# A change to a kernel

A Trainium2 kernel in Tile for eight cores. Each change is traced through the code before it is run; then its result is given, and at the end why.

## The inputs

From the reference program:

~~~python
kernel_name = 'mk_conv_attn_hybrid_d2_conv_nchw128_6d66e5'
~~~

The reference program's inputs, by name, type and shape, before any split over the cores:

~~~text
x: bfloat16 [8, 128, 56, 56]
L0_conv_offset_w: bfloat16 [18, 128, 3, 3]
L0_conv_offset_b: bfloat16 [18]
L0_conv_conv_w: bfloat16 [128, 128, 3, 3]
L1_attn_Wq: bfloat16 [128, 128]
L1_attn_Wk: bfloat16 [128, 128]
L1_attn_Wv: bfloat16 [128, 128]
L1_ffn_gate_w: bfloat16 [64, 128]
L1_ffn_gate_b: bfloat16 [64]
L1_ffn_weight1: bfloat16 [64, 129, 512]
L1_ffn_weight2: bfloat16 [64, 513, 128]
~~~

## The kernel

This version passes the check below. Parts that the changes do not touch are left out, as marked.

~~~python
import numpy as np
import concourse.bass as bass
import concourse.tile as tile
from concourse import mybir
from concourse.libnrt import PhysicalAddress, get_dma_mask_from_physical, logical_to_physical_core_id
from concourse.kernels.custom_comms.mesh import tile_mesh_alltoall_device
F32 = mybir.dt.float32
BF16 = mybir.dt.bfloat16
FP16 = mybir.dt.float16
I32 = mybir.dt.int32
AF = mybir.ActivationFunctionType
ALU = mybir.AluOpType
AX = mybir.AxisListType
GROUPS = [list(range(8))]
H = W = 56
T = H * W
NT = 25
PENALTY = 2.0
MAGIC = 12582912.0
OFF_LIM = 1.999
SCORE_LIM = 60.0
CHUNKS = ((0, 4), (4, 14), (14, 26))
NP = 26 * 128
def input_shard_spec():
    eight = ("core_a", "core_b", "hbm")
    return {
        "x": (eight, None, None, None),
        "L1_ffn_weight1": (eight, None, None),
        "L1_ffn_weight2": (eight, None, None),
    }
def tok(i):
    return min(128, T - 128 * i)
def strip_rows(b):
    if b == 0:
        return 0, 8
    if b == 9:
        return 48, 8
    return 5 * b + 3, 5
def const_tables():
    base = np.zeros((128, 26, 18), np.float32)
    org = np.zeros((128, 26, 18), np.float32)
# ... lines 42 to 73 left out
    valid = np.zeros((16, NP), np.float32)
# ... lines 75 to 79 left out
    valid[9] = 1.0
# ... lines 81 to 87 left out
    mneg = np.where(qq < kk, -30000.0, 0.0).astype(np.float32)
    return dict(base=base, org=org, gm=gm, valid=valid, grp=grp, blockmask=blockmask,
                mneg=mneg, ident=np.eye(128, dtype=np.float32))
def kernel(tc, ins, outs):
# ... lines 92 to 96 left out
    with contextlib.ExitStack() as st:
        const = st.enter_context(tc.sbuf_pool(name="const", bufs=1))
        keep = st.enter_context(tc.sbuf_pool(name="keep", bufs=1))
        x_sb = keep.tile([128, T], BF16, name="x_sb")
# ... lines 101 to 103 left out
        identf = const.tile([128, 128], F32, name="identf")
        nc.sync.dma_start(out=identf[:], in_=tabs["ident"][:, :])
        grp = const.tile([128, 128], F32, name="grp")
        nc.sync.dma_start(out=grp[:], in_=tabs["grp"][:, :])
        ident = const.tile([128, 128], BF16, name="ident")
        nc.vector.tensor_copy(ident[:], identf[:])
        ident16 = const.tile([128, 128], FP16, name="ident16")
        nc.vector.tensor_copy(ident16[:], identf[:])
        ow = const.tile([18, 128, 9], BF16, name="ow")
        nc.scalar.dma_start(out=ow[:], in_=ins["L0_conv_offset_w"].rearrange("o c y x -> o c (y x)"))
        cw = const.tile([128, 128, 9], BF16, name="cw")
        nc.scalar.dma_start(out=cw[:], in_=ins["L0_conv_conv_w"].rearrange("o c y x -> o c (y x)"))
        base = const.tile([128, 26, 18], F32, name="base")
        nc.sync.dma_start(out=base[:], in_=tabs["base"][:, :, :])
        org = const.tile([128, 26, 18], F32, name="org")
        nc.sync.dma_start(out=org[:], in_=tabs["org"][:, :, :])
        gm = const.tile([128, 3, 121], FP16, name="gm")
        nc.gpsimd.dma_start(out=gm[:], in_=tabs["gm"][:, :, :])
        valid = const.tile([16, NP], BF16, name="valid")
        nc.gpsimd.dma_start(out=valid[:], in_=tabs["valid"][:, :])
        mneg = const.tile([128, 128], BF16, name="mneg")
        nc.gpsimd.dma_start(out=mneg[:], in_=tabs["mneg"][:, :])
        bmask = const.tile([9, 9, 18], F32, name="bmask")
        nc.sync.dma_start(out=bmask[:], in_=tabs["blockmask"][:, :, :])
        wq = const.tile([128, 128], BF16, name="wq")
        nc.sync.dma_start(out=wq[:], in_=ins["L1_attn_Wq"][:, :])
        wk = const.tile([128, 128], BF16, name="wk")
        nc.sync.dma_start(out=wk[:], in_=ins["L1_attn_Wk"][:, :])
        wv = const.tile([128, 128], BF16, name="wv")
        nc.sync.dma_start(out=wv[:], in_=ins["L1_attn_Wv"][:, :])
        gw = const.tile([64, 128], BF16, name="gw")
        nc.sync.dma_start(out=gw[:], in_=ins["L1_ffn_gate_w"][:, :])
        gb = const.tile([64, 1], BF16, name="gb")
        nc.sync.dma_start(out=gb[:], in_=ins["L1_ffn_gate_b"].rearrange("(e o) -> e o", o=1))
        bc32 = const.tile([16, 36], F32, name="bc32")
        nc.vector.memset(bc32[:], 0.0)
        ob = const.tile([16, 18], BF16, name="ob")
        nc.sync.dma_start(out=ob[9:10, :], in_=ins["L0_conv_offset_b"].rearrange("(o e) -> o e", o=1))
        w1 = const.tile([128, 8, 512], BF16, name="w1")
        nc.gpsimd.dma_start(out=w1[:], in_=ins["L1_ffn_weight1"][:, 0:128, :].rearrange("e d h -> d e h"))
        w2 = const.tile([128, 8, 4, 128], BF16, name="w2")
        for e in range(8):
            nc.gpsimd.dma_start(out=w2[:, e], in_=ins["L1_ffn_weight2"][e, 0:512, :].rearrange("(k p) o -> p k o", p=128))
        b1r = const.tile([32, 128], BF16, name="b1r")
        for e in range(8):
            nc.gpsimd.dma_start(out=b1r[4 * e:4 * e + 4, :], in_=ins["L1_ffn_weight1"][e, 128, :].rearrange("(k p) -> k p", p=128))
        b2r = const.tile([8, 128], BF16, name="b2r")
        nc.gpsimd.dma_start(out=b2r[:], in_=ins["L1_ffn_weight2"][:, 512, :])
        gbf = const.tile([64, 1], F32, name="gbf")
        nc.vector.tensor_copy(gbf[:], gb[:])
        onesc = const.tile([128, 1], BF16, name="onesc")
        nc.vector.memset(onesc[:], 1.0)
        epsc = const.tile([128, 1], F32, name="epsc")
        nc.vector.memset(epsc[:], 1e-5)
        woT = const.tile([128, 9, 18], F32, name="woT")
        cwT = const.tile([128, 9, 128], BF16, name="cwT")
        amat = const.tile([128, 128], BF16, name="amat")
        wvx = const.tile([128, 129], BF16, name="wvx")
        gwT = const.tile([128, 64], BF16, name="gwT")
        b1T = const.tile([128, 32], F32, name="b1T")
        b2T = const.tile([128, 8], F32, name="b2T")
        wsp = const.tile([128, 9, 36], BF16, name="wsp")
        bcs = const.tile([16, 36], BF16, name="bcs")
        flagv = keep.tile([128, 4], F32, name="flagv")
        nc.vector.memset(flagv[:], 0.0)
        t1 = keep.tile([128, NT, 128], F32, name="t1")
        that = keep.tile([128, NT, 129], BF16, name="that")
        nc.gpsimd.memset(that[:, :, 128:129], 1.0)
        thatT = keep.tile([128, T], BF16, name="thatT")
        qT = keep.tile([128, T], BF16, name="qT")
        with contextlib.ExitStack() as cs:
            cp = cs.enter_context(tc.sbuf_pool(name="cp", bufs=1))
            cw2 = cs.enter_context(tc.sbuf_pool(name="cw2", bufs=2))
            tmp = cs.enter_context(tc.sbuf_pool(name="tmp", bufs=1))
            st_p = cs.enter_context(tc.sbuf_pool(name="stp", bufs=3))
            ps_sg = cs.enter_context(tc.psum_pool(name="ps_sg", bufs=1))
            ps_sm = cs.enter_context(tc.psum_pool(name="ps_sm", bufs=3))
            ps_mi = cs.enter_context(tc.psum_pool(name="ps_mi", bufs=2))
            xpad = cp.tile([128, 3472], BF16, name="xpad")
            nc.gpsimd.memset(xpad[:], 0.0)
            nc.gpsimd.tensor_copy(xpad[:, 0:3364].rearrange("c (h w) -> c h w", h=58)[:, 1:57, 1:57], x_sb.rearrange("c (h w) -> c h w", h=56))
            stats = cp.tile([128, 7, 6], F32, name="stats")
            for i in range(7):
                nc.vector.bn_stats(stats[:, i, :], x_sb[:, 448 * i:448 * (i + 1)])
            mv = cp.tile([128, 2], F32, name="mv")
            nc.vector.bn_aggr(mv[:], stats[:])
            ex = cp.tile([128, 2], F32, name="ex")
            nc.vector.tensor_copy(ex[:, 0:1], mv[:, 0:1])
            nc.vector.scalar_tensor_tensor(ex[:, 1:2], mv[:, 0:1], mv[:, 0:1], mv[:, 1:2], ALU.mult, ALU.add)
            pg = ps_mi.tile([128, 512], F32, name="mi")
            nc.tensor.matmul(pg[:, 0:2], grp[:], ex[:])
            gst = cp.tile([128, 6], F32, name="gst")
            nc.vector.tensor_copy(gst[:, 0:2], pg[:, 0:2])
            nc.vector.scalar_tensor_tensor(gst[:, 2:3], gst[:, 0:1], gst[:, 0:1], gst[:, 1:2], ALU.mult, ALU.subtract)
            nc.scalar.activation(gst[:, 3:4], gst[:, 2:3], AF.Ln, bias=epsc[:], scale=-1.0)
            nc.scalar.activation(gst[:, 4:5], gst[:, 3:4], AF.Exp, scale=-0.5)
            rstd = gst[:, 4:5]
            nc.vector.scalar_tensor_tensor(gst[:, 5:6], gst[:, 0:1], -1.0, rstd, ALU.mult, ALU.mult)
            xh = cp.tile([128, 10, 56, 11], BF16, name="xh")
            xim = x_sb.rearrange("c (h w) -> c h w", h=56)
            for bx in range(10):
                nc.vector.tensor_scalar(xh[:, bx], xim[:, :, 5 * bx:5 * bx + 11], rstd, gst[:, 5:6], ALU.mult, ALU.add)
            po = ps_mi.tile([128, 1024], BF16, name="mi")
            for n in range(9):
                nc.tensor.transpose(po[:, 18 * n:18 * n + 18], ow[:, :, n], ident[0:18, 0:18])
            nc.vector.tensor_copy(woT.rearrange("c n o -> c (n o)"), po[:, 0:162])
            for h in range(2):
                nn = range(0, 5) if h == 0 else range(5, 9)
                pc = ps_mi.tile([128, 1024], BF16, name="mi")
                for i, n in enumerate(nn):
                    nc.tensor.transpose(pc[:, 128 * i:128 * i + 128], cw[:, :, n], ident[:])
                nc.scalar.copy(cwT[:, nn[0]:nn[-1] + 1, :].rearrange("c n o -> c (n o)"), pc[:, 0:128 * len(nn)])
            wr = cp.tile([128, 9, 18], F32, name="wr")
# ... lines 217 to 219 left out
            mb = cp.tile([128, 9], F32, name="mb")
            nc.vector.tensor_copy(mb[:], gst[:, 0:1].to_broadcast([128, 9]))
            pb = ps_mi.tile([128, 512], F32, name="mi")
            nc.tensor.matmul(pb[0:9, 0:162], mb[:], wr.rearrange("c n o -> c (n o)"))
            bt = cp.tile([9, 9, 18], F32, name="bt")
            nc.vector.tensor_mul(bt.rearrange("a n o -> a (n o)"), pb[0:9, 0:162], bmask.rearrange("a n o -> a (n o)"))
            bs = cp.tile([9, 18], F32, name="bs")
            nc.vector.tensor_reduce(bs[:], bt.rearrange("a n o -> a o n"), axis=AX.X, op=ALU.add)
            nc.vector.tensor_scalar(bc32[0:9, 0:18], bs[:], -1.0, None, ALU.mult)
            nc.vector.tensor_copy(bcs[0:16, :], bc32[:])
            nc.vector.tensor_sub(bc32[0:9, 18:36], bc32[0:9, 0:18], bcs[0:9, 0:18])
            nc.vector.tensor_copy(bcs[0:9, 18:36], bc32[0:9, 18:36])
            nc.sync.dma_start(out=bcs[9:10, 0:18], in_=ob[9:10, :])
            pa = ps_mi.tile([128, 512], F32, name="mi")
            nc.tensor.matmul(pa[:, 0:128], wq[:], wk[:])
            nc.scalar.activation(amat[:], pa[:, 0:128], AF.Copy, scale=float(128 ** -0.5))
            wvf = cp.tile([128, 1], F32, name="wvf")
            nc.vector.tensor_copy(wvf[:], wv[:, 0:1])
            wvd = cp.tile([128, 128], BF16, name="wvd")
            nc.vector.memset(wvd[:], 0.0)
            nc.vector.tensor_scalar(wvd[:, 0:127], wv[:, 1:128], wvf[:], None, ALU.subtract)
            pv = ps_mi.tile([128, 1024], BF16, name="mi")
            nc.tensor.transpose(pv[:, 0:128], wvd[:], ident[:])
            nc.tensor.transpose(pv[:, 128:192], gw[:], ident[0:64, 0:64])
            nc.tensor.transpose(pv[:, 192:224], b1r[:], ident[0:32, 0:32])
            nc.tensor.transpose(pv[:, 224:232], b2r[:], ident[0:8, 0:8])
            nc.scalar.copy(wvx[:, 0:128], pv[:, 0:128])
            nc.scalar.copy(wvx[:, 128:129], ident[:, 127:128])
            nc.scalar.copy(gwT[:], pv[:, 128:192])
            nc.scalar.copy(b1T[:], pv[:, 192:224])
            nc.scalar.copy(b2T[:], pv[:, 224:232])
            xw_p = cs.enter_context(tc.sbuf_pool(name="xw_p", bufs=4))
            xws = {}
            def windows(b):
                xw = xw_p.tile([128, 10, 128], BF16, name="xw")
                xws[b] = xw
                for half in range(2):
                    pw = ps_mi.tile([128, 1024], BF16, name="mi")
                    for i in range(5):
                        bx = 5 * half + i
                        nc.tensor.transpose(pw[0:121, 128 * i:128 * i + 128], xh[:, bx, 5 * b:5 * b + 11, :].rearrange("c h w -> c (h w)"), ident[:])
                    k = 5 * half
                    dst = xw[0:121, k:k + 5, :].rearrange("p k c -> p (k c)")
                    if half:
                        nc.scalar.copy(dst, pw[0:121, 0:640])
                    else:
                        nc.vector.tensor_copy(dst, pw[0:121, 0:640])
            ft = cp.tile([128, NP], FP16, name="ft")
            def features(a, b):
                n_t = b - a
                po = ps_mi.tile([128, 512], F32, name="mi")
# ... lines 271 to 277 left out
                def tl(name, k, dt=F32):
                    full = tmp.tile([128, 12, k], dt, name=name)
                    return full[:, 0:n_t, :]
# ... lines 281 to 289 left out
                Q, FR, AB = tl("Q", 18), tl("FR", 18), tl("AB", 18)
# ... lines 291 to 294 left out
                A, B = AB[:, :, 0:9], AB[:, :, 9:18]
                F = tmp.tile([128, 12, 96], FP16, name="F")
                nc.gpsimd.memset(F[:], 0.0)
                Fv = F[:, 0:n_t, :].rearrange("p t (g r) -> p t g r", g=3)[:, :, :, 0:27].rearrange("p t g (j k) -> p t g j k", j=3)
                def row(k):
                    return Fv[:, :, :, :, k]
                def v4(ap):
                    return ap.rearrange("p t (g j) -> p t g j", g=3)
                z, om = tl("z", 9), tl("om", 18)
# ... lines 304 to 341 left out
                for t0 in range(a, b, 4):
                    k = min(4, b - t0)
                    pt = ps_mi.tile([128, 1024], FP16, name="mi")
# ... lines 345 to 347 left out
            xo = cp.tile([128, 9, T], BF16, name="xo")
            xov = xo.rearrange("c n (h w) -> c n h w", h=56)
            evk = [0]
            def evac(dst, src, relu=False):
                evk[0] += 1
                if evk[0] % 9 < 5:
                    if relu:
                        nc.scalar.activation(dst, src, AF.Relu)
                    else:
                        nc.scalar.copy(dst, src)
                else:
                    if relu:
                        nc.vector.tensor_scalar(dst, src, 0.0, None, ALU.max)
                    else:
                        nc.vector.tensor_copy(dst, src)
            def sample(b):
                r0, rn = strip_rows(b)
                ncol = rn * 56
                S = cw2.tile([128, 9, 448], BF16, name="S")
                Sv = S[0:121, :, 0:ncol].rearrange("s n (r w) -> s n r w", r=rn)
                for j in range(3):
                    sg = ps_sg.tile([128, 3, 512], F32, name="sg")
                    for g in range(3):
                        nc.tensor.matmul(sg[0:121, g, 0:ncol], gm[32 * g:32 * g + 27, j, :], ft[32 * g:32 * g + 27, r0 * 58:(r0 + rn) * 58].rearrange("k (r w) -> k r w", w=58)[:, :, 0:56])
                    evac(S[0:121, j:j + 7:3, 0:ncol], sg[0:121, :, 0:ncol], relu=True)
                def one(bx, cols, c0, n0, n1, dst):
                    nc.tensor.matmul(dst, xws[b][0:121, bx, :], Sv[:, n0:n1, :, c0:c0 + cols])
                def xdst(n0, n1, c0, cols):
                    return xov[:, n0:n1, r0:r0 + rn, c0:c0 + cols]
                for bx, c0 in ((0, 0), (9, 48)):
                    for n0, n1 in (((0, 9),) if rn == 5 else ((0, 5), (5, 9))):
                        p = ps_sm.tile([128, 512], F32, name="sm")
                        v = p[:, 0:(n1 - n0) * rn * 8].rearrange("c (n r w) -> c n r w", n=n1 - n0, r=rn)
                        one(bx, 8, c0, n0, n1, v)
                        evac(xdst(n0, n1, c0, 8), v)
                if rn == 5:
                    for bx in range(1, 9, 2):
                        p = ps_sm.tile([128, 512], F32, name="sm")
                        v = p[:, 0:450].rearrange("c (n r w) -> c n r w", n=9, r=5)
                        for i in range(2):
                            one(bx + i, 5, 5 * (bx + i) + 3, 0, 9, v[:, :, :, 5 * i:5 * i + 5])
                        evac(xdst(0, 9, 5 * bx + 3, 10), v)
                else:
                    for bx in range(1, 9):
                        p = ps_sm.tile([128, 512], F32, name="sm")
                        v = p[:, 0:360].rearrange("c (n r w) -> c n r w", n=9, r=8)
                        one(bx, 5, 5 * bx + 3, 0, 9, v)
                        evac(xdst(0, 9, 5 * bx + 3, 5), v)
            def project(i0, i1):
                p = ps_mi.tile([128, 512], F32, name="mi")
                n_full = sum(tok(i) for i in range(i0, i1))
                for i in range(i0, i1):
                    m = tok(i)
                    dst = p[0:m, 128 * (i - i0):128 * (i - i0) + 128]
                    for n in range(9):
                        nc.tensor.matmul(dst, xo[:, n, 128 * i:128 * i + m], cwT[:, n, :], start=(n == 0), stop=False)
                    nc.tensor.matmul(dst, x_sb[:, 128 * i:128 * i + m], ident[:], start=False, stop=True)
                pr = tok(i0)
                nc.scalar.copy(t1[0:pr, i0:i1, :].rearrange("p i c -> p (i c)"), p[0:pr, 0:128 * (i1 - i0)])
                layer_norm([t1[0:tok(i), i, :] for i in range(i0, i1)], [that[0:tok(i), i, 0:128] for i in range(i0, i1)], st_p)
                pt = ps_mi.tile([128, 1024], BF16, name="mi")
                for i in range(i0, i1):
                    m = tok(i)
                    nc.tensor.transpose(pt[:, 128 * (i - i0):128 * (i - i0) + m], that[0:m, i, 0:128], ident[0:m, 0:m])
                sl = slice(128 * i0, 128 * i0 + n_full)
                nc.vector.tensor_copy(thatT[:, sl], pt[:, 0:n_full])
                pq = ps_mi.tile([128, 512], F32, name="mi")
                nc.tensor.matmul(pq[:, 0:n_full], amat[:], thatT[:, sl])
                nc.scalar.copy(qT[:, sl], pq[:, 0:n_full])
            def layer_norm(srcs, dsts, pool):
                k = len(srcs)
                m = srcs[0].shape[0]
                bst = pool.tile([128, 4, 6], F32, name="bst")
                bmv = pool.tile([128, 4, 2], F32, name="bmv")
                rs = pool.tile([128, 4], F32, name="rs")
                for i, s in enumerate(srcs):
                    nc.vector.bn_stats(bst[0:m, i, :], s)
                    nc.vector.bn_aggr(bmv[0:m, i, :], bst[0:m, i, :])
                nc.scalar.activation(rs[0:m, 0:k], bmv[0:m, 0:k, 1], AF.Ln, bias=epsc[0:m, :])
                nc.scalar.activation(rs[0:m, 0:k], rs[0:m, 0:k], AF.Exp, scale=-0.5)
                for i, (s, d) in enumerate(zip(srcs, dsts)):
                    nc.vector.tensor_scalar(d, s, bmv[0:m, i, 0:1], rs[0:m, i:i + 1], ALU.subtract, ALU.mult)
            windows(0)
            features(*CHUNKS[0])
            windows(1)
            features(*CHUNKS[1])
            done = 0
            for b in range(10):
                if b == 1:
                    features(*CHUNKS[2])
                if b >= 2:
                    windows(b)
                sample(b)
                r0, rn = strip_rows(b)
                ready = (r0 + rn) * 56 // 128
                if b == 9:
                    ready = NT
                while done < ready:
                    nxt = min(done + 4, ready, 24 if done < 24 else NT)
                    if nxt - done < 4 and b < 9:
                        break
                    project(done, nxt)
                    done = nxt
        keep2 = st.enter_context(tc.sbuf_pool(name="keep2", bufs=1))
        t2b = keep2.tile([128, NT, 128], BF16, name="t2b")
        h2 = keep2.tile([128, NT, 128], BF16, name="h2")
        L = keep2.tile([64, T], F32, name="L")
        cand = keep2.tile([64, 56], F32, name="cand")
        qn = keep2.tile([128, 1], F32, name="qn")
        with contextlib.ExitStack() as cs:
            ap_ = cs.enter_context(tc.sbuf_pool(name="ap", bufs=3))
            stq = cs.enter_context(tc.sbuf_pool(name="stq", bufs=3))
            ps_s = cs.enter_context(tc.psum_pool(name="ps_s", bufs=2))
            ps_o = cs.enter_context(tc.psum_pool(name="ps_o", bufs=1))
            ps_m = cs.enter_context(tc.psum_pool(name="ps_m", bufs=3))
            for j in range(7):
                q0 = 512 * j
                nq = min(512, T - q0)
                nk = min(4 * (j + 1), NT)
                units = []
                offd = list(range(4 * j))
                per = 2 if nq == 512 else 16
                for a in range(0, len(offd), per):
                    g = []
                    for z, i in enumerate(offd[a:a + per]):
                        if nq == 512:
                            g.append((z, 0, i, 0, 512, False))
# ... lines 475 to 482 left out
                po = ps_o.tile([128, 512], F32, name="po")
                total = sum(len(u[0]) for u in units)
                cnt = 0
                for g, banks, wid in units:
                    s_ps = ps_s.tile([128, 2, 512], F32, name="s")
                    rows = tok(g[0][2])
                    for slot, col, i, qo, w, diag in g:
                        dst = s_ps[0:tok(i), slot, col:col + w]
                        nc.tensor.matmul(dst, thatT[:, 128 * i:128 * i + tok(i)], qT[:, q0 + qo:q0 + qo + w], start=True, stop=not diag)
                        if diag:
                            m = min(128, w, tok(i))
                            nc.tensor.matmul(s_ps[0:tok(i), slot, col:col + m], ident[0:tok(i), 0:tok(i)], mneg[0:tok(i), 0:m], start=False, stop=True)
                    pT = ap_.tile([128, 2, 512], BF16, name="pT")
                    used = max(s for s, *_ in g) + 1
                    lastw = max(c + w for s, c, _, _, w, _ in g if s == used - 1)
                    if used == 2 and lastw == 512:
                        nc.scalar.activation(pT[0:rows, :, :], s_ps[0:rows, :, :], AF.Exp)
                    else:
                        if used == 2:
                            nc.scalar.activation(pT[0:rows, 0, :], s_ps[0:rows, 0, :], AF.Exp)
                        nc.scalar.activation(pT[0:rows, used - 1, 0:lastw], s_ps[0:rows, used - 1, 0:lastw], AF.Exp)
                    for slot, col, i, qo, w, diag in g:
                        nc.tensor.matmul(po[:, qo:qo + w], that[0:tok(i), i, 1:129], pT[0:tok(i), slot, col:col + w], start=(cnt == 0), stop=(cnt == total - 1))
                        cnt += 1
                osb = ap_.tile([128, 512], BF16, name="osb")
                nc.vector.tensor_copy(osb[:, 0:nq], po[:, 0:nq])
                its = list(range(4 * j, nk))
                for i in its:
                    m = tok(i)
                    pm = ps_m.tile([128, 512], F32, name="m")
                    nc.tensor.matmul(pm[0:m, 0:129], osb[:, 128 * (i - 4 * j):128 * (i - 4 * j) + m], wvx[:])
                    rd = stq.tile([128, 1], F32, name="rd")
                    nc.vector.reciprocal(rd[0:m, :], pm[0:m, 128:129])
                    nc.vector.scalar_tensor_tensor(t2b[0:m, i, :], pm[0:m, 0:128], rd[0:m, :], t1[0:m, i, :], ALU.mult, ALU.add)
                layer_norm([t2b[0:tok(i), i, :] for i in its], [h2[0:tok(i), i, :] for i in its], stq)
                pt = ps_m.tile([128, 1024], BF16, name="m")
                for i in its:
                    m = tok(i)
                    nc.tensor.transpose(pt[:, 128 * (i - 4 * j):128 * (i - 4 * j) + m], h2[0:m, i, :], ident[0:m, 0:m])
                hT = ap_.tile([128, 512], BF16, name="hT")
                nc.vector.tensor_copy(hT[:, 0:nq], pt[:, 0:nq])
                pl = ps_m.tile([128, 512], F32, name="m")
                nc.tensor.matmul(pl[0:64, 0:nq], gwT[:], hT[:, 0:nq])
                nc.scalar.activation(L[:, q0:q0 + nq], pl[0:64, 0:nq], AF.Identity, bias=gbf[:])
                nc.vector.max(cand[:, 8 * j:8 * j + 8], L[:, q0:q0 + nq])
        D = keep2.tile([64, T], BF16, name="D")
        pooled = keep2.tile([128, 64], BF16, name="pooled")
        recv1 = keep2.tile([128, 8, 8], BF16, name="recv1")
        send2 = keep2.tile([128, 8, 8], BF16, name="send2")
        recv2 = keep2.tile([128, 8, 8], BF16, name="recv2")
        outT = keep2.tile([128, T], BF16, name="outT")
        gath = keep2.tile([128, 8, T], BF16, name="gath")
        with contextlib.ExitStack() as cs:
            fp = cs.enter_context(tc.sbuf_pool(name="fp", bufs=1))
            fp3 = cs.enter_context(tc.sbuf_pool(name="fp3", bufs=3))
            ps_a = cs.enter_context(tc.psum_pool(name="ps_a", bufs=3))
            ps_1 = cs.enter_context(tc.psum_pool(name="ps_1", bufs=1))
            top8 = fp.tile([64, 8], F32, name="top8")
            nc.vector.max(top8[:], cand[:])
            nmax = fp.tile([64, 1], F32, name="nmax")
            nc.vector.tensor_scalar(nmax[:], top8[:, 0:1], -1.0, None, ALU.mult)
            pr = fp.tile([64, T], F32, name="pr")
            zs = fp.tile([64, 1], F32, name="zs")
            nc.scalar.activation(pr[:], L[:], AF.Exp, bias=nmax[:], accum_out=zs[:])
            rz = fp.tile([64, 1], F32, name="rz")
            nc.vector.reciprocal(rz[:], zs[:])
            Lr = fp.tile([64, T], F32, name="Lr")
            nc.vector.match_replace(Lr[:], top8[:], L[:], -3.0e38)
            dg = fp.tile([64, 64], BF16, name="dg")
            nc.vector.tensor_scalar(dg[:], ident[0:64, 0:64], rz[:], None, ALU.mult)
            pp = ps_1.tile([128, 64], F32, name="pp")
            for a in range(0, NT, 4):
# ... lines 555 to 557 left out
                pd = ps_a.tile([128, 512], F32, name="pd")
# ... lines 559 to 561 left out
                dT = fp3.tile([128, 256], BF16, name="dT")
# ... lines 563 to 567 left out
            ph = ps_1.tile([128, 32, 8], F32, name="ph")
# ... lines 569 to 571 left out
            hb = fp.tile([128, 32, 8], F32, name="hb")
            nc.vector.tensor_tensor(hb[:], ph[:], b1T[:].unsqueeze(2).to_broadcast([128, 32, 8]), ALU.add)
            hg = fp.tile([128, 32, 8], BF16, name="hg")
            nc.scalar.activation(hg[:], hb[:], AF.Gelu)
            py = ps_1.tile([128, 8, 8], F32, name="py")
# ... lines 577 to 581 left out
            pz = ps_1.tile([64, 128], BF16, name="pz")
            nc.tensor.transpose(pz[:], recv2.rearrange("p r e -> p (r e)"), ident[:])
            oe = fp.tile([64, 128], BF16, name="oe")
            nc.vector.tensor_scalar(oe[:], pz[:], rz[:], None, ALU.mult)
            for a in range(0, NT, 4):
                b = min(a + 4, NT)
                c0, c1 = 128 * a, min(128 * b, T)
                pf = ps_a.tile([128, 512], F32, name="pd")
# ... lines 590 to 597 left out
        gather_out(tc, nc, out, outT, gath, pid)
def gather_out(tc, nc, out, outT, gath, pid):
    outv = out.rearrange("b c h w -> c b (h w)")
    with tc.collective(replica_groups=GROUPS, shared_outs=[gath[:]], sems=1) as cc:
        (recv,) = cc.sems
        for arm in tc.SwitchCoreId([mybir.EngineType.Pool], n=512):
            rank = arm.logical % 8
            root = logical_to_physical_core_id(arm.logical - rank, arm.node_id_4 & 1, trn_type="TRN2")
            if rank == 0:
                cc.wait_entry_barrier(synchronizes=[gath[:]])
                inc = 0
                for r in range(1, 8):
                    ph = logical_to_physical_core_id(arm.logical + r, arm.node_id_4 & 1, trn_type="TRN2")
                    inc += bin(get_dma_mask_from_physical(ph, root)).count("1")
                cc.wait_inc(recv, inc, acquire=[gath[:]])
            else:
                mask = get_dma_mask_from_physical(arm.pa.phys, root)
# ... lines 615 to 620 left out
~~~

## The check

Each version is built for the chip and then run in the instruction-level simulator with its race detector on. The run must end, and the outputs must be finite and agree with the reference within bounds. A version can fail by a data race, a semaphore race, a deadlock, NaN or inf, wrong values, a read of memory that it has not written, or a refusal by the build. The simulator fills memory that was never written with NaN and refuses most reads of bytes that still belong to an earlier tile. Tile gives a tile its slot at its first write; tiles of one tag take their slots in the order in which the code first writes them, while other ready work may be reordered; a deadlock over slots is found when the kernel is built. The race detector takes semaphore waits and drains, with what follows from them, as order. Queue order serves between TensorE's matmuls and transposes, except in the row-tile case below; on another engine it does not order a compute instruction's write after an earlier compute instruction's read, whatever the distance. It also counts as data races, when nothing orders them, two engines on one PSUM bank and 32-partition quadrant, reads included; two matmuls from different row tiles of one tiling mode into one bank and quadrant; and two Pool instructions in which different Q7 cores both read or both write the same 16 partitions, the cores being counted from each operand's start partition. A wait on an engine's compute instruction covers its earlier compute instructions. Most reads of SBUF or PSUM bytes last written under another tensor's name are refused, padding included.

## Change 1, to the kernel above

~~~diff
--- before.py
+++ after.py
@@ -151,8 +151,6 @@
         nc.gpsimd.dma_start(out=b2r[:], in_=ins["L1_ffn_weight2"][:, 512, :])
         gbf = const.tile([64, 1], F32, name="gbf")
         nc.vector.tensor_copy(gbf[:], gb[:])
-        onesc = const.tile([128, 1], BF16, name="onesc")
-        nc.vector.memset(onesc[:], 1.0)
         epsc = const.tile([128, 1], F32, name="epsc")
         nc.vector.memset(epsc[:], 1e-5)
         woT = const.tile([128, 9, 18], F32, name="woT")
@@ -164,13 +162,51 @@
         b2T = const.tile([128, 8], F32, name="b2T")
         wsp = const.tile([128, 9, 36], BF16, name="wsp")
         bcs = const.tile([16, 36], BF16, name="bcs")
+        gst = keep.tile([128, 6], F32, name="gst")
         flagv = keep.tile([128, 4], F32, name="flagv")
         nc.vector.memset(flagv[:], 0.0)
+        bad = keep.tile([1, 1], I32, name="bad")
+        onesf = keep.tile([128, 1], F32, name="onesf")
+        nc.vector.memset(onesf[:], 1.0)
         t1 = keep.tile([128, NT, 128], F32, name="t1")
         that = keep.tile([128, NT, 129], BF16, name="that")
         nc.gpsimd.memset(that[:, :, 128:129], 1.0)
         thatT = keep.tile([128, T], BF16, name="thatT")
         qT = keep.tile([128, T], BF16, name="qT")
+        def project_tiles(xo, ps_mi, st_p, i0, i1):
+            p = ps_mi.tile([128, 512], F32, name="mi")
+            n_full = sum(tok(i) for i in range(i0, i1))
+            for i in range(i0, i1):
+                m = tok(i)
+                dst = p[0:m, 128 * (i - i0):128 * (i - i0) + 128]
+                for n in range(9):
+                    nc.tensor.matmul(dst, xo[:, n, 128 * i:128 * i + m], cwT[:, n, :], start=(n == 0), stop=False)
+                nc.tensor.matmul(dst, x_sb[:, 128 * i:128 * i + m], ident[:], start=False, stop=True)
+            pr = tok(i0)
+            nc.scalar.copy(t1[0:pr, i0:i1, :].rearrange("p i c -> p (i c)"), p[0:pr, 0:128 * (i1 - i0)])
+            layer_norm([t1[0:tok(i), i, :] for i in range(i0, i1)], [that[0:tok(i), i, 0:128] for i in range(i0, i1)], st_p)
+            pt = ps_mi.tile([128, 1024], BF16, name="mi")
+            for i in range(i0, i1):
+                m = tok(i)
+                nc.tensor.transpose(pt[:, 128 * (i - i0):128 * (i - i0) + m], that[0:m, i, 0:128], ident[0:m, 0:m])
+            sl = slice(128 * i0, 128 * i0 + n_full)
+            nc.vector.tensor_copy(thatT[:, sl], pt[:, 0:n_full])
+            pq = ps_mi.tile([128, 512], F32, name="mi")
+            nc.tensor.matmul(pq[:, 0:n_full], amat[:], thatT[:, sl])
+            nc.scalar.copy(qT[:, sl], pq[:, 0:n_full])
+        def layer_norm(srcs, dsts, pool):
+            k = len(srcs)
+            m = srcs[0].shape[0]
+            bst = pool.tile([128, 4, 6], F32, name="bst")
+            bmv = pool.tile([128, 4, 2], F32, name="bmv")
+            rs = pool.tile([128, 4], F32, name="rs")
+            for i, s in enumerate(srcs):
+                nc.vector.bn_stats(bst[0:m, i, :], s)
+                nc.vector.bn_aggr(bmv[0:m, i, :], bst[0:m, i, :])
+            nc.scalar.activation(rs[0:m, 0:k], bmv[0:m, 0:k, 1], AF.Ln, bias=epsc[0:m, :])
+            nc.scalar.activation(rs[0:m, 0:k], rs[0:m, 0:k], AF.Exp, scale=-0.5)
+            for i, (s, d) in enumerate(zip(srcs, dsts)):
+                nc.vector.tensor_scalar(d, s, bmv[0:m, i, 0:1], rs[0:m, i:i + 1], ALU.subtract, ALU.mult)
         with contextlib.ExitStack() as cs:
             cp = cs.enter_context(tc.sbuf_pool(name="cp", bufs=1))
             cw2 = cs.enter_context(tc.sbuf_pool(name="cw2", bufs=2))
@@ -192,7 +228,6 @@
             nc.vector.scalar_tensor_tensor(ex[:, 1:2], mv[:, 0:1], mv[:, 0:1], mv[:, 1:2], ALU.mult, ALU.add)
             pg = ps_mi.tile([128, 512], F32, name="mi")
             nc.tensor.matmul(pg[:, 0:2], grp[:], ex[:])
-            gst = cp.tile([128, 6], F32, name="gst")
             nc.vector.tensor_copy(gst[:, 0:2], pg[:, 0:2])
             nc.vector.scalar_tensor_tensor(gst[:, 2:3], gst[:, 0:1], gst[:, 0:1], gst[:, 1:2], ALU.mult, ALU.subtract)
             nc.scalar.activation(gst[:, 3:4], gst[:, 2:3], AF.Ln, bias=epsc[:], scale=-1.0)
@@ -233,6 +268,16 @@
             pa = ps_mi.tile([128, 512], F32, name="mi")
             nc.tensor.matmul(pa[:, 0:128], wq[:], wk[:])
             nc.scalar.activation(amat[:], pa[:, 0:128], AF.Copy, scale=float(128 ** -0.5))
+            a8 = cp.tile([128, 128], F32, name="a8")
+            nc.vector.tensor_scalar(a8[:], amat[:], 128.0 / SCORE_LIM, None, ALU.mult)
+            b2_ = ps_mi.tile([128, 512], F32, name="mi")
+            nc.tensor.matmul(b2_[:, 0:128], a8[:], a8[:])
+            a8b = cp.tile([128, 128], F32, name="a8b")
+            nc.vector.tensor_copy(a8b[:], b2_[:, 0:128])
+            b4_ = ps_mi.tile([128, 512], F32, name="mi")
+            nc.tensor.matmul(b4_[:, 0:128], a8b[:], a8b[:])
+            a8c = cp.tile([128, 128], F32, name="a8c")
+            nc.scalar.activation(a8c[:], b4_[:, 0:128], AF.Square, accum_out=flagv[:, 3:4])
             wvf = cp.tile([128, 1], F32, name="wvf")
             nc.vector.tensor_copy(wvf[:], wv[:, 0:1])
             wvd = cp.tile([128, 128], BF16, name="wvd")
@@ -394,39 +439,19 @@
                         one(bx, 5, 5 * bx + 3, 0, 9, v)
                         evac(xdst(0, 9, 5 * bx + 3, 5), v)
             def project(i0, i1):
-                p = ps_mi.tile([128, 512], F32, name="mi")
-                n_full = sum(tok(i) for i in range(i0, i1))
-                for i in range(i0, i1):
-                    m = tok(i)
-                    dst = p[0:m, 128 * (i - i0):128 * (i - i0) + 128]
-                    for n in range(9):
-                        nc.tensor.matmul(dst, xo[:, n, 128 * i:128 * i + m], cwT[:, n, :], start=(n == 0), stop=False)
-                    nc.tensor.matmul(dst, x_sb[:, 128 * i:128 * i + m], ident[:], start=False, stop=True)
-                pr = tok(i0)
-                nc.scalar.copy(t1[0:pr, i0:i1, :].rearrange("p i c -> p (i c)"), p[0:pr, 0:128 * (i1 - i0)])
-                layer_norm([t1[0:tok(i), i, :] for i in range(i0, i1)], [that[0:tok(i), i, 0:128] for i in range(i0, i1)], st_p)
-                pt = ps_mi.tile([128, 1024], BF16, name="mi")
-                for i in range(i0, i1):
-                    m = tok(i)
-                    nc.tensor.transpose(pt[:, 128 * (i - i0):128 * (i - i0) + m], that[0:m, i, 0:128], ident[0:m, 0:m])
-                sl = slice(128 * i0, 128 * i0 + n_full)
-                nc.vector.tensor_copy(thatT[:, sl], pt[:, 0:n_full])
-                pq = ps_mi.tile([128, 512], F32, name="mi")
-                nc.tensor.matmul(pq[:, 0:n_full], amat[:], thatT[:, sl])
-                nc.scalar.copy(qT[:, sl], pq[:, 0:n_full])
-            def layer_norm(srcs, dsts, pool):
-                k = len(srcs)
-                m = srcs[0].shape[0]
-                bst = pool.tile([128, 4, 6], F32, name="bst")
-                bmv = pool.tile([128, 4, 2], F32, name="bmv")
-                rs = pool.tile([128, 4], F32, name="rs")
-                for i, s in enumerate(srcs):
-                    nc.vector.bn_stats(bst[0:m, i, :], s)
-                    nc.vector.bn_aggr(bmv[0:m, i, :], bst[0:m, i, :])
-                nc.scalar.activation(rs[0:m, 0:k], bmv[0:m, 0:k, 1], AF.Ln, bias=epsc[0:m, :])
-                nc.scalar.activation(rs[0:m, 0:k], rs[0:m, 0:k], AF.Exp, scale=-0.5)
-                for i, (s, d) in enumerate(zip(srcs, dsts)):
-                    nc.vector.tensor_scalar(d, s, bmv[0:m, i, 0:1], rs[0:m, i:i + 1], ALU.subtract, ALU.mult)
+                project_tiles(xo, ps_mi, st_p, i0, i1)
+            def flag():
+                fm = cp.tile([128, 2], F32, name="fm")
+                nc.vector.tensor_reduce(fm[:, 0:1], flagv[:, 0:3], axis=AX.X, op=ALU.max)
+                nc.vector.tensor_scalar(fm[:, 1:2], fm[:, 0:1], OFF_LIM, None, ALU.is_lt)
+                pz = ps_mi.tile([128, 512], F32, name="mi")
+                nc.tensor.matmul(pz[0:1, 0:1], fm[:, 1:2], onesf[:], start=True, stop=True)
+                nc.tensor.matmul(pz[0:1, 1:2], flagv[:, 3:4], onesf[:], start=True, stop=True)
+                fl = cp.tile([1, 4], F32, name="fl")
+                nc.vector.tensor_scalar(fl[:, 0:1], pz[0:1, 0:1], 127.5, None, ALU.is_gt)
+                nc.vector.tensor_scalar(fl[:, 1:2], pz[0:1, 1:2], 1.0, None, ALU.is_lt)
+                nc.vector.tensor_tensor(fl[:, 2:3], fl[:, 0:1], fl[:, 1:2], ALU.mult)
+                nc.vector.tensor_scalar(bad[:], fl[:, 2:3], -1.0, 1.0, ALU.mult, ALU.add)
             windows(0)
             features(*CHUNKS[0])
             windows(1)
@@ -435,6 +460,7 @@
             for b in range(10):
                 if b == 1:
                     features(*CHUNKS[2])
+                    flag()
                 if b >= 2:
                     windows(b)
                 sample(b)
@@ -453,7 +479,144 @@
         h2 = keep2.tile([128, NT, 128], BF16, name="h2")
         L = keep2.tile([64, T], F32, name="L")
         cand = keep2.tile([64, 56], F32, name="cand")
-        qn = keep2.tile([128, 1], F32, name="qn")
+        def finish(j, po, ap_, stq, ps_m):
+            nq = min(512, T - 512 * j)
+            q0 = 512 * j
+            nk = min(4 * (j + 1), NT)
+            osb = ap_.tile([128, 512], BF16, name="osb")
+            nc.vector.tensor_copy(osb[:, 0:nq], po[:, 0:nq])
+            its = list(range(4 * j, nk))
+            for i in its:
+                m = tok(i)
+                pm = ps_m.tile([128, 512], F32, name="m")
+                nc.tensor.matmul(pm[0:m, 0:129], osb[:, 128 * (i - 4 * j):128 * (i - 4 * j) + m], wvx[:])
+                rd = stq.tile([128, 1], F32, name="rd")
+                nc.vector.reciprocal(rd[0:m, :], pm[0:m, 128:129])
+                nc.vector.scalar_tensor_tensor(t2b[0:m, i, :], pm[0:m, 0:128], rd[0:m, :], t1[0:m, i, :], ALU.mult, ALU.add)
+            layer_norm([t2b[0:tok(i), i, :] for i in its], [h2[0:tok(i), i, :] for i in its], stq)
+            pt = ps_m.tile([128, 1024], BF16, name="m")
+            for i in its:
+                m = tok(i)
+                nc.tensor.transpose(pt[:, 128 * (i - 4 * j):128 * (i - 4 * j) + m], h2[0:m, i, :], ident[0:m, 0:m])
+            hT = ap_.tile([128, 512], BF16, name="hT")
+            nc.vector.tensor_copy(hT[:, 0:nq], pt[:, 0:nq])
+            pl = ps_m.tile([128, 512], F32, name="m")
+            nc.tensor.matmul(pl[0:64, 0:nq], gwT[:], hT[:, 0:nq])
+            nc.scalar.activation(L[:, q0:q0 + nq], pl[0:64, 0:nq], AF.Identity, bias=gbf[:])
+            nc.vector.max(cand[:, 8 * j:8 * j + 8], L[:, q0:q0 + nq])
+        def slow_conv():
+            with contextlib.ExitStack() as cs:
+                sp = cs.enter_context(tc.sbuf_pool(name="sp", bufs=1))
+                sp2 = cs.enter_context(tc.sbuf_pool(name="sp2", bufs=2))
+                dp = cs.enter_context(tc.tile_pool(name="dp", bufs=1, space=bass.MemoryType.DRAM))
+                ps = cs.enter_context(tc.psum_pool(name="ps_slow", bufs=2))
+                xo = sp.tile([128, 9, T], BF16, name="xo_s")
+                table = dp.tile([3600, 128], BF16, name="table")
+                with contextlib.ExitStack() as c2:
+                    q1 = c2.enter_context(tc.sbuf_pool(name="q1", bufs=1))
+                    zt = q1.tile([120, 3840], BF16, name="zt")
+                    nc.vector.memset(zt[:], 0.0)
+                    nc.sync.dma_start(out=table[:, :].rearrange("(p a) c -> p (a c)", p=120), in_=zt[:])
+                    xn = q1.tile([128, T], BF16, name="xn")
+                    nc.vector.tensor_scalar(xn[:], x_sb[:], gst[:, 4:5], gst[:, 5:6], ALU.mult, ALU.add)
+                    xr = q1.tile([56, 56, 128], BF16, name="xr")
+                    for y in range(56):
+                        pt = ps.tile([128, 1024], BF16, name="pt")
+                        nc.tensor.transpose(pt[0:56, 0:128], xn[:, 56 * y:56 * y + 56], ident[:])
+                        nc.vector.tensor_copy(xr[:, y, :], pt[0:56, 0:128])
+                    tv = table[:, :].rearrange("(y x) c -> x y c", x=60)
+                    for y in range(56):
+                        nc.sync.dma_start(out=tv[2:58, 2 + y, :], in_=xr[:, y, :])
+                with contextlib.ExitStack() as c2:
+                    q1 = c2.enter_context(tc.sbuf_pool(name="q2", bufs=1))
+                    ci = q1.tile([128, 26, 9, 3], I32, name="ci")
+                    cw_ = q1.tile([128, 26, 9, 3], F32, name="cw_")
+                    with contextlib.ExitStack() as c3:
+                        q3 = c3.enter_context(tc.sbuf_pool(name="q3", bufs=1))
+                        xpad = q3.tile([128, 3472], BF16, name="xpad_s")
+                        nc.vector.memset(xpad[:], 0.0)
+                        nc.vector.tensor_copy(xpad[:, 0:3364].rearrange("c (h w) -> c h w", h=58)[:, 1:57, 1:57], x_sb.rearrange("c (h w) -> c h w", h=56))
+                        P, Q, Gt = (q3.tile([128, 26, 18], F32, name=nm) for nm in ("Ps", "Qs", "Gs"))
+                        for t in range(26):
+                            po = ps.tile([128, 512], F32, name="pc")
+                            for n in range(9):
+                                ky, kx = n // 3, n % 3
+                                nc.tensor.matmul(po[:, 0:36], xpad[:, 128 * t + 58 * ky + kx:128 * t + 58 * ky + kx + 128], wsp[:, n, :], start=(n == 0), stop=False)
+                            nc.tensor.matmul(po[:, 0:36], valid[0:10, 128 * t:128 * t + 128], bcs[0:10, :], start=False, stop=True)
+                            nc.scalar.copy(Q[:, t, :], po[:, 18:36])
+                            nc.vector.tensor_tensor(P[:, t, :], po[:, 0:18], Q[:, t, :], ALU.add)
+                        nc.vector.tensor_tensor(P[:], P[:], base[:], ALU.add)
+                        nc.vector.tensor_scalar(P[:], P[:], -1.0, 57.5, ALU.max, ALU.min)
+                        nc.vector.tensor_scalar(Q[:], P[:], MAGIC, MAGIC, ALU.add, ALU.subtract)
+                        nc.vector.tensor_tensor(Gt[:], Q[:], P[:], ALU.is_gt)
+                        nc.vector.tensor_tensor(Q[:], Q[:], Gt[:], ALU.subtract)
+                        nc.vector.tensor_tensor(P[:], P[:], Q[:], ALU.subtract)
+                        fy, fx = P[:, :, 0:9], P[:, :, 9:18]
+                        i0 = Gt[:, :, 0:9]
+                        nc.vector.tensor_scalar(i0, Q[:, :, 0:9], 60.0, 61.0, ALU.mult, ALU.add)
+                        nc.vector.tensor_tensor(i0, i0, Q[:, :, 9:18], ALU.add)
+                        nc.vector.tensor_copy(ci[:, :, :, 0], i0)
+                        nc.vector.tensor_scalar(ci[:, :, :, 1], i0, 1.0, None, ALU.add)
+                        nc.vector.tensor_scalar(ci[:, :, :, 2], i0, 60.0, None, ALU.add)
+                        oy, ox = Gt[:, :, 0:9], Gt[:, :, 9:18]
+                        nc.vector.tensor_scalar(Gt[:], P[:], -1.0, 1.0, ALU.mult, ALU.add)
+                        nc.vector.tensor_scalar(Q[:, :, 0:9], fx, 0.0, None, ALU.is_equal)
+                        nc.vector.tensor_tensor(cw_[:, :, :, 0], oy, Q[:, :, 0:9], ALU.mult)
+                        nc.vector.tensor_tensor(cw_[:, :, :, 1], oy, fx, ALU.mult)
+                        nc.vector.tensor_tensor(cw_[:, :, :, 2], fy, ox, ALU.mult)
+                    for n in range(9):
+                        xt = q1.tile([128, 3328], BF16, name="xt")
+                        for t in range(26):
+                            acc = sp2.tile([128, 128], F32, name="acc")
+                            for k in range(3):
+                                gk = sp2.tile([128, 128], BF16, name="gk%d" % k)
+                                nc.gpsimd.indirect_dma_start(out=gk[:], out_offset=None, in_=table[:, :], in_offset=bass.IndirectOffsetOnAxis(ap=ci[:, t, n, k:k + 1], axis=0))
+                                if k == 0:
+                                    nc.vector.tensor_scalar(acc[:], gk[:], cw_[:, t, n, 0:1], None, ALU.mult)
+                                else:
+                                    nc.vector.scalar_tensor_tensor(acc[:], gk[:], cw_[:, t, n, k:k + 1], acc[:], ALU.mult, ALU.add)
+                            ab = sp2.tile([128, 128], BF16, name="ab")
+                            nc.vector.tensor_copy(ab[:], acc[:])
+                            pt = ps.tile([128, 1024], BF16, name="pt")
+                            nc.tensor.transpose(pt[:, 0:128], ab[:], ident[:])
+                            nc.scalar.copy(xt[:, 128 * t:128 * t + 128], pt[:, 0:128])
+                        nc.vector.tensor_copy(xo[:, n, :].rearrange("c (h w) -> c h w", w=56), xt[:, 0:3248].rearrange("c (h w) -> c h w", w=58)[:, :, 0:56])
+                for i in range(0, NT, 4):
+                    project_tiles(xo, ps, sp2, i, min(i + 4, NT) if i < 24 else NT)
+        def slow_attention():
+            with contextlib.ExitStack() as cs:
+                sp = cs.enter_context(tc.sbuf_pool(name="sa", bufs=2))
+                stq = cs.enter_context(tc.sbuf_pool(name="stqs", bufs=2))
+                ps = cs.enter_context(tc.psum_pool(name="ps_sa", bufs=2))
+                ps_o = cs.enter_context(tc.psum_pool(name="ps_sao", bufs=1))
+                ps_m = cs.enter_context(tc.psum_pool(name="ps_sam", bufs=2))
+                for j in range(7):
+                    po = ps_o.tile([128, 512], F32, name="po")
+                    for i in range(4 * j, min(4 * j + 4, NT)):
+                        m = tok(i)
+                        n = 128 * i + m
+                        sc = sp.tile([128, T], F32, name="sc")
+                        for a in range(0, n, 512):
+                            w = min(512, n - a)
+                            pz = ps.tile([128, 512], F32, name="pz")
+                            nc.tensor.matmul(pz[0:m, 0:w], qT[:, 128 * i:n], thatT[:, a:a + w])
+                            nc.vector.tensor_copy(sc[0:m, a:a + w], pz[0:m, 0:w])
+                        pz = ps.tile([128, 1024], BF16, name="pz")
+                        nc.tensor.transpose(pz[0:m, 0:m], mneg[0:m, 0:m], ident[0:m, 0:m])
+                        nc.vector.tensor_tensor(sc[0:m, 128 * i:n], sc[0:m, 128 * i:n], pz[0:m, 0:m], ALU.add)
+                        mx = stq.tile([128, 1], F32, name="mx")
+                        nc.vector.tensor_reduce(mx[0:m, :], sc[0:m, 0:n], axis=AX.X, op=ALU.max)
+                        nc.vector.tensor_scalar(mx[0:m, :], mx[0:m, :], -1.0, None, ALU.mult)
+                        pb = sp.tile([128, T], BF16, name="pb")
+                        nc.scalar.activation(pb[0:m, 0:n], sc[0:m, 0:n], AF.Exp, bias=mx[0:m, :])
+                        for k in range(i + 1):
+                            w = tok(k)
+                            pz = ps.tile([128, 1024], BF16, name="pz")
+                            nc.tensor.transpose(pz[0:w, 0:m], pb[0:m, 128 * k:128 * k + w], ident[0:m, 0:m])
+                            pk = sp.tile([128, 128], BF16, name="pk")
+                            nc.vector.tensor_copy(pk[0:w, 0:m], pz[0:w, 0:m])
+                            nc.tensor.matmul(po[:, 128 * (i - 4 * j):128 * (i - 4 * j) + m], that[0:w, k, 1:129], pk[0:w, 0:m], start=(k == 0), stop=(k == i))
+                    finish(j, po, sp, stq, ps_m)
         with contextlib.ExitStack() as cs:
             ap_ = cs.enter_context(tc.sbuf_pool(name="ap", bufs=3))
             stq = cs.enter_context(tc.sbuf_pool(name="stq", bufs=3))
@@ -504,27 +667,11 @@
                     for slot, col, i, qo, w, diag in g:
                         nc.tensor.matmul(po[:, qo:qo + w], that[0:tok(i), i, 1:129], pT[0:tok(i), slot, col:col + w], start=(cnt == 0), stop=(cnt == total - 1))
                         cnt += 1
-                osb = ap_.tile([128, 512], BF16, name="osb")
-                nc.vector.tensor_copy(osb[:, 0:nq], po[:, 0:nq])
-                its = list(range(4 * j, nk))
-                for i in its:
-                    m = tok(i)
-                    pm = ps_m.tile([128, 512], F32, name="m")
-                    nc.tensor.matmul(pm[0:m, 0:129], osb[:, 128 * (i - 4 * j):128 * (i - 4 * j) + m], wvx[:])
-                    rd = stq.tile([128, 1], F32, name="rd")
-                    nc.vector.reciprocal(rd[0:m, :], pm[0:m, 128:129])
-                    nc.vector.scalar_tensor_tensor(t2b[0:m, i, :], pm[0:m, 0:128], rd[0:m, :], t1[0:m, i, :], ALU.mult, ALU.add)
-                layer_norm([t2b[0:tok(i), i, :] for i in its], [h2[0:tok(i), i, :] for i in its], stq)
-                pt = ps_m.tile([128, 1024], BF16, name="m")
-                for i in its:
-                    m = tok(i)
-                    nc.tensor.transpose(pt[:, 128 * (i - 4 * j):128 * (i - 4 * j) + m], h2[0:m, i, :], ident[0:m, 0:m])
-                hT = ap_.tile([128, 512], BF16, name="hT")
-                nc.vector.tensor_copy(hT[:, 0:nq], pt[:, 0:nq])
-                pl = ps_m.tile([128, 512], F32, name="m")
-                nc.tensor.matmul(pl[0:64, 0:nq], gwT[:], hT[:, 0:nq])
-                nc.scalar.activation(L[:, q0:q0 + nq], pl[0:64, 0:nq], AF.Identity, bias=gbf[:])
-                nc.vector.max(cand[:, 8 * j:8 * j + 8], L[:, q0:q0 + nq])
+                finish(j, po, ap_, stq, ps_m)
+        badv = nc.values_load(bad[0:1, 0:1], min_val=0, max_val=1)
+        with tc.If(badv != 0, preferred_fallthrough_block=False):
+            slow_conv()
+            slow_attention()
         D = keep2.tile([64, T], BF16, name="D")
         pooled = keep2.tile([128, 64], BF16, name="pooled")
         recv1 = keep2.tile([128, 8, 8], BF16, name="recv1")
~~~

### Trace

1. The hunks, in order.
 - `onesc` is dropped.
 - `gst` moves from `cp` to `keep`. `bad` [1,1] I32 and `onesf` [128,1] F32 enter `keep`, and `project_tiles` and `layer_norm` move outward.
 - The chain `a8`, `b2_`, `a8b`, `b4_`, `a8c` appears. It uses tag `mi` twice and writes `flagv[:, 3:4]`.
 - `project` forwards to `project_tiles`. `flag()` is new and is called at b == 1.
 - `qn` is dropped. `finish`, `slow_conv` and `slow_attention` are new.
 - The attention loop calls `finish`, then `values_load`, then `tc.If` around both slow routines.

2. Removed and moved names. No printed line reads `onesc` or `qn`; omitted lines cannot be checked. `gst` is written under its new allocation by `tensor_copy(gst[:, 0:2], pg[:, 0:2])` before its first read. Its columns 4 and 5 are read again in `slow_conv` after `cp` has closed, which the move to `keep` permits. `project_tiles` calls `layer_norm` by name at call time, after its definition. Nothing is left open among the printed lines.

3. Are the operands of the `a8` chain legal? `a8` is F32 from BF16 `amat`, both in SBUF. `matmul(b2_[:, 0:128], a8[:], a8[:])` writes 512 bytes of one bank. `a8b` copies it to SBUF, and the second product does the same in the other slot. Square reads PSUM, writes `a8c`, and writes its sum to `flagv[:, 3:4]`. Tag `mi` has two slots, and each tile is evacuated before a third is needed. Banks in this phase stay 3 (`sg`) + 3 (`sm`) + 2 (`mi`) = 8. Legal.

4. Does `flag()` read written data? `flagv[:, 0:3]` is covered by the memset, and further writers would be in the omitted part of `features`. The call follows `features(*CHUNKS[2])` at b == 1, so all three chunks are issued. `fm[:, 1:2]` is written before the matmul. Two matmuls with `start=True` go to columns 0 and 1 of one bank. The second clears the written-bits but not the data, as the Trainium skill's PSUM page states, and neither column accumulates, so both values survive. `fl` columns 0, 1 and 2 are each written before being read. `bad` becomes 1 − product, that is 0 or 1, which fits `min_val=0, max_val=1`. Tile orders the cross-engine steps. Closed by the disjoint columns.

5. What value does `bad` take? Product 1 needs all 128 partitions below 1.999 and the summed square of B² below 1. With A the 128/60-scaled `amat`, B = AᵀA, so the sum is that of eighth powers of A's singular values. For weights near 1/√128, `amat`'s largest singular value is about 2.6/11.3 = 0.23, scaled to 0.49, and 0.49⁸ is about 0.003. Even 128 such values stay below 1. The weights' actual scale is not printed. The passing fast path already needs offsets inside its window, so `bad` = 0 is likely, and the conditional body would then be skipped at run time but still built.

6. `finish` against the removed text. `q0`, `nq` and `nk` are recomputed: j = 0 gives 0, 512, 4; j = 3 gives 1536, 512, 16; j = 6 gives 3072, 64, 25. The body is line for line the old one, with pools passed in. `L` and `cand` are covered over all seven trips. Equivalent.

7. PSUM inside the conditional. `ps_slow` has tags `pt`, `pc` and `mi` at two slots each: 6 banks. `slow_attention` has `pz` 2, `po` 1, `m` 2: 5 banks. The fast pools closed before. In `slow_attention` all matmuls into `po` start at partition 0, and each i opens its group with k = 0 and finishes it before the next i, in its own columns. The `start` of i = 1 clears only bits of the finished i = 0 columns. Fine.

8. Shapes in `slow_conv`. `zt` is 120 × 3840, and 3600 × 128 = 120 × 3840. `tv[2:58, 2 + y, :]` is 56 × 128, matching `xr[:, y, :]`. At t = 25, n = 8 the `xpad` slice ends at 3200 + 118 + 128 = 3446, below 3472. `xt[:, 0:3248]` is 56 × 58. The `project_tiles` trips are 0–4, …, 20–24, 24–25, so the 64-row tile stands alone. The index is at most 57·60 + 61 + 57 = 3538, plus 60 = 3598, below 3600; the least is −60 + 61 − 1 = 0. The GpSimd indirect gather takes one I32 index per partition. The DRAM table dependencies are Tile's. Legal.

9. SBUF space.
 - Printed `const` sums to about 40,758 bytes and `keep` to 38,114.
 - `keep2` up to `cand` is 6400 + 6400 + 12,544 + 224 = 25,568. That makes 104,440.
 - `xo_s` adds 56,448 and `q1` 7680 + 6272 + 14,336 = 28,288, with a few KiB of `sp2`: about 194,000 against about 212,800.
 - `q2` with `q3` or `xt` is smaller than `q1`.
 - The later `keep2` tiles (`gath` 50,176, `D` and `outT` 6272 each, the rest 512) are first written after the conditional. If the pool claimed them from its opening, the sum would be 167,672 + 56,448 = 224,120, over the limit.
 - Slots are given at first write, so `gath` holds no bytes during `slow_conv`. That closes the question unless pools reserve whole extents, which the Trainium skill does not say.

10. Space in the first phase. The printed sum of `const`, `keep`, `cp`, `cw2`, `xw_p` and `stp` is about 191,500, with 1.5 KiB added by the chain. The rest of `tmp` is omitted, so the total cannot be formed; the growth is small.

11. Slow weights. Only three corners appear, with weight 0 masked by `fx == 0`. Whether this matches the reference rests on omitted tables, and it matters only when `bad` = 1.

12. Neighbours around the conditional. `values_load` reads `bad` long after its writer, and Tile supplies the wait. `t1`, `thatT`, `qT`, `L` and `cand` are rewritten only inside the unit, so fast-path readers precede it and later readers follow.

13. Weighing. No certain fault is found. The riskiest access is the 56 KiB `xo_s` while `keep2` is open, closed by slot assignment at first write; a refusal for space is the main alternative. Next come wrong values from the slow path should the flag fire. The forecast is a pass with moderate confidence.

Verdict before the run: it passes the check (chance of passing: 64 in 100).

### Result

The version was refused by the build.

~~~text
ValueError: Not enough space for pool "sp" with 55.125 kb per partition, max_allocated=0 in MemoryType.SB. There was 43.71875 kb per partition left
Pool allocated at kernel.py:574
~~~

## Trying a fix

The message says that pool "sp" needs 55.125 KiB and 43.71875 KiB are left. The first number is `xo_s` alone: 9 x 3136 x 2 = 56,448 bytes. The second, 44,768 bytes, leaves about 168,100 of about 212,800 taken, which is step 9's whole-pool sum of 167,672 bytes plus about 400, likely padding. So `keep2` claims its full extent when it opens. `D`, `pooled`, `recv1`, `send2`, `recv2`, `outT` and `gath`, 63,232 bytes of it, are created only after `slow_conv`, whose new `xo_s` no longer fits beside them. The repair can keep them out of any pool open during the conditional. A pool opened after it does so without shrinking `xo_s` or changing the slow routines.

~~~diff
--- before.py
+++ after.py
@@ -673,11 +673,12 @@
             slow_conv()
             slow_attention()
-        D = keep2.tile([64, T], BF16, name="D")
-        pooled = keep2.tile([128, 64], BF16, name="pooled")
-        recv1 = keep2.tile([128, 8, 8], BF16, name="recv1")
-        send2 = keep2.tile([128, 8, 8], BF16, name="send2")
-        recv2 = keep2.tile([128, 8, 8], BF16, name="recv2")
-        outT = keep2.tile([128, T], BF16, name="outT")
-        gath = keep2.tile([128, 8, T], BF16, name="gath")
+        keep3 = st.enter_context(tc.sbuf_pool(name="keep3", bufs=1))
+        D = keep3.tile([64, T], BF16, name="D")
+        pooled = keep3.tile([128, 64], BF16, name="pooled")
+        recv1 = keep3.tile([128, 8, 8], BF16, name="recv1")
+        send2 = keep3.tile([128, 8, 8], BF16, name="send2")
+        recv2 = keep3.tile([128, 8, 8], BF16, name="recv2")
+        outT = keep3.tile([128, T], BF16, name="outT")
+        gath = keep3.tile([128, 8, T], BF16, name="gath")
         with contextlib.ExitStack() as cs:
             fp = cs.enter_context(tc.sbuf_pool(name="fp", bufs=1))
~~~

Moving 63,232 bytes to `keep3` leaves about 108,000 during the conditional. `xo_s` takes 56,448, `sp2` about 3,400 and `q1` 28,288, so roughly 20,000 remain; `sa` needs about 42,240 on its own. The last phase keeps its former total. The new overlap of `keep3` with attention and slow-path bytes resembles the earlier overlap of `keep2` with `cp`. A second fault inside the conditional, never yet simulated, is the main risk; a pass is more likely. Chance of passing: 74 in 100.

The patched version passed the check.

The run confirms that moving the seven tiles to `keep3` cures the space refusal: `sp` fits, and no second fault appeared in the build or the simulated run, though the patched version was not run on a chip. It does not show that the conditional body ran, since `bad` is not reported. The patch gives up no part of the change. It writes no wait of its own, but where tiles of `keep3` lie on bytes of pools closed earlier, Tile makes their first writes wait for the last uses there. The forecast's gap of about 400 bytes put down to padding remains likely, not shown.

## Why change 1 failed

The deciding rule is that a pool's space covers all its tiles from its opening, however late they are first written. It is read from the refusal, whose remainder fits only that count. Before the change, the only pools opened between the early and late tiles of `keep2` in SBUF were `ap` and `stq`. Their printed tiles, about 12 KiB and under 1 KiB, fitted beside the whole of `keep2`.

On a chip. The build refuses this version, so no program exists and nothing reaches a chip.

The trace in hindsight. Step 9 computed the deciding case exactly, "167,672 + 56,448 = 224,120, over the limit", and then dismissed it with "Slots are given at first write, so `gath` holds no bytes during `slow_conv`." That carried a rule about a tile's slot within its pool over to the pool's extent in SBUF. Step 9 named the exception, pools that reserve whole extents, but did not pursue it. Step 13 repeated the false closure, while it named a refusal for space as the main alternative.

The printed code called for more weight on that branch. `keep2` is opened before the conditional, `gath = keep2.tile([128, 8, T], BF16, name="gath")` is declared under the same pool after it, and `sp` opens in between. The total missed by about 11,300 bytes, far more than padding or rounding could hide. Neither result shows whether the slow path's arithmetic was ever run, so the pass of the patched version leaves step 11 open.

To carry over. When a change opens a large pool while an older pool is still open, charge the older pool for all the tiles it ever declares, including those after the new pool closes. If the sum does not fit, tiles needed only later can go in a pool opened later.
